# A change to a kernel

A Trainium2 kernel in Tile. Each change is traced through the code before it is run; then its result is given, and at the end why.

## The inputs

The reference program's inputs, by name, type and shape:

~~~text
x: float32 [4096, 512]
adj: int32 [4096, 4096]
L0_gnn_WQ: float32 [512, 512]
L0_gnn_WK: float32 [512, 512]
L0_gnn_WV: float32 [512, 512]
L0_gnn_we: float32 [1, 64]
L0_gnn_be: float32 [1]
L1_gnn_W_self: float32 [512, 512]
L1_gnn_b_self: float32 [512]
L1_gnn_W_nb: float32 [512, 512]
L1_gnn_b_nb: float32 [512]
L1_gnn_W_comb: float32 [1024, 512]
L1_gnn_b_comb: float32 [512]
~~~

## The kernel

This version passes the check below. Parts that the changes do not touch are left out, as marked.

~~~python
from contextlib import ExitStack
import concourse.bass as bass
import concourse.tile as tile
from concourse import mybir
from concourse.bass import ds, ts
from concourse.masks import make_identity
from concourse._compat import with_exitstack
F32 = mybir.dt.float32
BF16 = mybir.dt.bfloat16
I32 = mybir.dt.int32
AF = mybir.ActivationFunctionType
ALU = mybir.AluOpType
# ... lines 13 to 15 left out
P = 128
D = 512
NC = D // P
H = 8
HD = D // H
# ... lines 21 to 25 left out
    st = pool.tile([P, n, 6], F32, tag="ln_st", name="ln_st")
# ... lines 27 to 69 left out
):
    nc = tc.nc
    N = x.shape[0]
    KT = N // P
# ... lines 74 to 82 left out
    dram = ctx.enter_context(tc.tile_pool(name="dram", bufs=1, space=DRAM))
# ... lines 84 to 94 left out
    with ExitStack() as l0:
# ... lines 96 to 98 left out
        e_all = rpool.tile([P, KT, H], F32, tag="e_all", name="e_all")
        with ExitStack() as pa:
# ... lines 101 to 105 left out
            def load_x(b):
                xt = ap.tile([P, TB, D], F32, tag="xt", name="xt")
                nc.sync.dma_start(
                    xt, x[ds(b * TB * P, TB * P), :].rearrange("(t p) f -> p t f", p=P)
# ... lines 110 to 113 left out
            for name, w in (("wq", wqT), ("wk", wkT), ("wv", wvT)):
                t = wp.tile([P, NC, D], F32, tag=name, name=name)
                nc.sync.dma_start(t, w.rearrange("(c p) f -> p c f", p=P))
                ws.append(t)
# ... lines 118 to 126 left out
            for b in range(NB):
# ... lines 128 to 166 left out
                for t in range(TB):
                    pm = psm.tile([P, H, HD], F32, tag="pm", name="pv")
# ... lines 169 to 183 left out
                    pe = pse.tile([P, H], F32, tag="pe", name="pe")
# ... lines 185 to 196 left out
        with ExitStack() as pb:
            bp = pb.enter_context(tc.tile_pool(name="b", bufs=2))
            b3 = pb.enter_context(tc.tile_pool(name="b3", bufs=3))
# ... lines 200 to 228 left out
            def compare(u, s, hf):
                S, m = u["S"][s], u["m"][s]
                hd = b3.tile([P, HALF], BF16, tag="hd", name="hd")
                nc.vector.tensor_scalar(
                    hd, S[:, ts(hf, HALF)], m[:, 1:2], TIE, ALU.subtract, ALU.is_ge
                )
                u["hd"][s, hf] = hd
            def scores(u, j):
# ... lines 237 to 247 left out
                for s in range(2):
                    h = 4 * g + 2 * pr + s
                    nc.scalar.activation(
                        u["S"][s][:, ts(j, CH)],
# ... lines 252 to 256 left out
            def rowmax(u, hf):
                for s in range(2):
                    S, m = u["S"][s], u["m"][s]
                    nc.vector.tensor_tensor_reduce(
                        out=S[:, ts(hf, HALF)],
                        in0=S[:, ts(hf, HALF)],
# ... lines 263 to 283 left out
            def values(u, k, hT):
# ... lines 285 to 297 left out
                if gi == NG - 1:
# ... lines 299 to 304 left out
                    if pr == 1 and s == 1:
                        xo = bp.tile([P, 2 * P], F32, tag="xo", name="xo")
                        nc.vector.scalar_tensor_tensor(
                            xo, u["o"], 1.0 / H, u["xg"], ALU.mult, ALU.add
# ... lines 309 to 314 left out
            for ti in range(len(tiles) + 1):
                for pr in range(2):
                    u = None
                    if ti < len(tiles):
# ... lines 319 to 324 left out
                        u = {
                            "at": (g, qt, pr), "qT": qT, "xg": xg, "am": am, "o": o,
                            "S": [b3.tile([P, N], F32, tag="S", name="S") for _ in range(2)],
# ... lines 328 to 364 left out
    with ExitStack() as l1:
# ... lines 366 to 372 left out
        with ExitStack() as pf:
# ... lines 374 to 380 left out
            with tc.tile_pool(name="foldtmp", bufs=1) as ft:
                for k, (wT, bias, dst) in enumerate(((wselfT, bself, wS), (wnbT, bnb, wN))):
                    wt = ft.tile([P, NC, D], F32, tag="wt", name="wt")
                    nc.sync.dma_start(wt, wT.rearrange("(c p) f -> p c f", p=P))
                    wc = ft.tile([P, NC, D], F32, tag="wc", name="wc")
                    nc.sync.dma_start(wc, wcomb[ts(k, D), :].rearrange("(c p) f -> p c f", p=P))
                    bc = ft.tile([P, NC], F32, tag="bc", name="bc")
                    nc.sync.dma_start(bc, bias.rearrange("(c p) -> p c", p=P))
                    bw = ft.tile([P, NC, P], F32, tag="bw", name="bw")
                    for c in range(NC):
                        nc.vector.tensor_copy(bw[:, c, :], bc[:, c : c + 1].to_broadcast([P, P]))
                    for i in range(NC):
                        pm = psm.tile([P, D], F32, tag="pm", name="pmw")
                        for c in range(NC):
                            nc.tensor.matmul(
                                pm, wt[:, c, ts(i, P)], wc[:, c, :],
                                start=(c == 0), stop=(c == NC - 1),
                            )
                        nc.scalar.copy(dst[:, i, :], pm)
                    pm = psm.tile([P, D], F32, tag="pm", name="pmb")
                    for c in range(NC):
                        nc.tensor.matmul(
                            pm, bw[:, c, :], wc[:, c, :], start=(c == 0), stop=(c == NC - 1)
                        )
                    nc.vector.tensor_tensor(bb, pm, bb, ALU.add)
            fq = pf.enter_context(tc.tile_pool(name="f2", bufs=2))
            for qt in range(KT):
                xt = fq.tile([P, 1, D], F32, tag="xt", name="xt1")
                nc.sync.dma_start(xt[:, 0, :], x1_d[ts(qt, P), :])
                xn = fq.tile([P, 1, D], F32, tag="xn", name="xn1")
                layernorm(nc, fq, xt, xn, 1)
                pt = pst.tile([P, NC, P], F32, tag="pt", name="pt1")
                for c in range(NC):
                    nc.tensor.transpose(pt[:, c, :], xn[:, 0, ts(c, P)], ident)
                hT = fq.tile([P, NC, P], F32, tag="hT", name="hT1")
                nc.scalar.activation(hT, pt, AF.Relu)
                pg = psm.tile([P, D], F32, tag="pm", name="pg")
                pr_ = psm.tile([P, D], F32, tag="pm", name="pr")
                for dst, w in ((pg, wN), (pr_, wS)):
                    for c in range(NC):
                        nc.tensor.matmul(
                            dst, hT[:, c, :], w[:, c, :], start=(c == 0), stop=(c == NC - 1)
                        )
                split3(nc, fq, pg, Gs[:, qt, 0, :], Gs[:, qt, 1, :], Gs[:, qt, 2, :], [P, D])
                nc.vector.tensor_tensor(R[:, qt, :], pr_, bb, ALU.add)
        with ExitStack() as pc:
            cp = pc.enter_context(tc.tile_pool(name="c", bufs=3))
            psc = pc.enter_context(tc.tile_pool(name="psc", bufs=2, space=PSUM))
            for qt in range(KT):
                mT = cp.tile([P, KT, P], BF16, tag="mT1", name="mT1")
                nc.sync.dma_start(mT, mT_d[qt])
                x1 = cp.tile([P, D], F32, tag="x1", name="x1")
                nc.sync.dma_start(x1, x1_d[ts(qt, P), :])
                pa_ = psc.tile([P, D], F32, tag="agg", name="agg")
                for kt in range(KT):
                    for t in range(3):
                        nc.tensor.matmul(
                            pa_, mT[:, kt, :], Gs[:, kt, t, :],
                            start=(kt == 0 and t == 0), stop=(kt == KT - 1 and t == 2),
                        )
                y = cp.tile([P, D], F32, tag="y", name="y")
                nc.vector.scalar_tensor_tensor(
                    y, pa_, rdeg[:, qt : qt + 1], R[:, qt, :], ALU.mult, ALU.add
                )
                nc.vector.scalar_tensor_tensor(y, y, 0.0, x1, ALU.max, ALU.add)
                nc.gpsimd.dma_start(out[ts(qt, P), :], y)
SEG = 256
NPL = 4096 // SEG
LIST = 24
LEV = 4
BINS = 32
META = 64
M_L = 1
M_PEN = M_L + LIST
M_DEG = M_L + 2 * LIST
KR = D + 1
M_LN = M_DEG + 1
M_RD = M_LN + 2
ROW = D + META
M_X = ROW
ROWX = ROW + D
VKX = D + ROWX
VK = D + KR
CAPS = (24, 15, 14, 13, 12, 12, 12, 11, 11, 11, 10, 10, 10, 10, 9, 9,
        9, 9, 9, 8, 8, 8, 8, 8, 7, 7, 7, 7, 6, 6, 6, 5)
GRP = 4
VTILE = 14
LISTV = CAPS[VTILE]
FIRST = 4
GMAX = 10
DENSE = 8
Q32 = 32
HOTS = 6
STEEP = 512
MAGIC = 0x5F3759DF
def stats_of(nc, pool, x, mv):
    st = pool.tile([P, 6], F32, tag="st_s", name="st_s")
    nc.vector.bn_stats(st, x)
    nc.vector.bn_aggr(mv, st)
def newton(nc, pool, v, r, n, steps):
    c = pool.tile([P, n], F32, tag="nw_c", name="nw_c")
    for _ in range(steps):
        nc.vector.tensor_tensor(c, r, r, ALU.mult)
        nc.vector.tensor_tensor(c, c, v, ALU.mult)
        nc.vector.tensor_scalar(c, c, -0.5, 1.5, ALU.mult, ALU.add)
        nc.vector.tensor_tensor(r, r, c, ALU.mult)
@with_exitstack
def sparse_path(
    ctx, tc, x, adj, wqT, wkT, wvT, we, be, wselfT, bself, wnbT, bnb, wcomb, bcomb, out
):
    nc = tc.nc
    N = x.shape[0]
    KT = N // P
    TB = 2
    NB = KT // TB
    dram = ctx.enter_context(tc.tile_pool(name="sdram", bufs=1, space=DRAM))
    K_d = dram.tile([N + P, VKX], F32, tag="K_d", name="K_d")
    G_d = dram.tile([N + P, D], F32, tag="G_d", name="G_d")
    W_d = dram.tile([DENSE, P, 2, P], I32, tag="W_d", name="W_d")
    X1_d = dram.tile([N, 2, D], F32, tag="X1_d", name="X1_d")
    cp = ctx.enter_context(tc.tile_pool(name="sconst", bufs=1))
    ident = cp.tile([P, P], F32, tag="sid", name="sid")
    make_identity(nc, ident)
    identb = cp.tile([P, P], BF16, tag="sidb", name="sidb")
    beb = cp.tile([P, 1], F32, tag="sbe", name="sbe")
    hio = cp.tile([P, H], F32, tag="hio", name="hio")
    nc.gpsimd.iota(hio, [[1, H]], base=0, channel_multiplier=0, allow_small_or_imprecise_dtypes=True)
    ones = cp.tile([P, 1 + P // 2], F32, tag="s1", name="s1")
    nc.vector.memset(ones, 1.0)
    flags = cp.tile([P, KT], F32, tag="flags", name="flags")
    nc.vector.memset(flags, 0.0)
    nfl = [0]
    def flag_col():
        nfl[0] += 1
        return flags[:, nfl[0] - 1 : nfl[0]]
    perm = cp.tile([P, KT], I32, tag="perm", name="perm")
    sat = [sum(CAPS[:r]) for r in range(KT)]
    sidx = cp.tile([P, sum(CAPS)], I32, tag="sidx", name="sidx")
    smeta = cp.tile([P, KT, 8], F32, tag="smeta", name="smeta")
    cnts = cp.tile([P, KT], F32, tag="cnts", name="cnts")
    bb = cp.tile([P, D], F32, tag="sbb", name="sbb")
    wp = ctx.enter_context(tc.tile_pool(name="sw", bufs=1))
    EARLY_V = list(range(1, KT - 1, 2))
    late_v = [t for t in range(KT) if t not in EARLY_V]
    RING = 3
    SOON = 5
    BESIDE = 11
    room = wp.tile([P, KT * D], F32, tag="hT_R", name="room")
    HALF_R = KT * D // 2
    def hT(t):
        if t in EARLY_V:
            at = EARLY_V.index(t) % RING * D
        else:
            k = late_v0.index(t)
            at = (RING + k) * D if k < SOON else HALF_R + (k - SOON) * D
        return room[:, at : at + D].rearrange("p (c q) -> p c q", q=P)
    late_v0 = list(late_v)
    END_R = HALF_R + (len(late_v) - SOON) * D
    spare = [
        room[:, at : at + N // 2]
        for at in (HALF_R - N, HALF_R - N // 2, END_R)
    ]
    assert (RING + SOON) * D <= HALF_R - N and END_R + N // 2 <= KT * D
    F = room[:, 0:HALF_R].rearrange("p (c f) -> p c f", f=D)
    def load_fold(k):
        nc.sync.dma_start(
            F[:, ds(2 * k * NC, NC), :],
            (wselfT, wnbT)[k].rearrange("(c p) f -> p c f", p=P),
        )
        nc.sync.dma_start(
            F[:, ds((2 * k + 1) * NC, NC), :],
# ... lines 552 to 561 left out
    with ExitStack() as pa:
# ... lines 563 to 572 left out
        st = [dict() for _ in range(KT)]
# ... lines 574 to 577 left out
        def load_adj(t):
            halves = []
            for j in range(2):
# ... lines 581 to 586 left out
                halves.append(at)
# ... lines 588 to 636 left out
        def pads():
            for c in range(0, VKX, D):
                w = min(D, VKX - c)
                nc.gpsimd.dma_start(K_d[N : N + P, c : c + w], zero[:, 0:w])
            nc.gpsimd.memset(past, float(N))
            nc.gpsimd.dma_start(K_d[N : N + P, 2 * D : 2 * D + 1], past)
# ... lines 643 to 664 left out
        def masks(t, j):
# ... lines 666 to 670 left out
            st[t].setdefault("mk", []).append(mk)
# ... lines 672 to 722 left out
        def keys_out(t):
            ks = ap.tile([P, D], F32, tag="ks", name="ks")
            nc.vector.scalar_tensor_tensor(
                ks.rearrange("p (h d) -> p h d", h=H),
                st[t]["pk"].rearrange("p (h d) -> p h d", h=H), HD**-0.5,
                web.unsqueeze(1).to_broadcast([P, H, HD]), ALU.mult, ALU.add,
            )
            nc.gpsimd.dma_start(K_d[ts(t, P), D : 2 * D], ks)
# ... lines 731 to 734 left out
        def values_out(t, pv, pool, eng, vs=None):
            if vs is None:
                vs = pool.tile([P, D], F32, tag="gs", name="vs")
            nc.scalar.activation(vs, pv, AF.Copy, scale=1.0 / H)
            return eng.dma_start(K_d[ts(t, P), 0:D], vs)
# ... lines 740 to 751 left out
        def decode(t0, n):
# ... lines 753 to 815 left out
            nc.gpsimd.dma_start(
                K_d[ds(t0 * P, n * P), 2 * D + M_L : D + ROW].rearrange("(t p) f -> p t f", p=P),
# ... lines 818 to 834 left out
        for t in range(KT):
            on(load_x, t + 2 * XB)
            on(load_adj, t + 2)
            if t < FROM_X:
                nc.sync.dma_start(K_d[ts(t, P), D + M_X : VKX], st[t]["x"])
# ... lines 840 to 888 left out
            if t - 1 in BATCHES[1:]:
                if decoding:
                    decode_some(99)
                k = BATCHES.index(t - 1)
# ... lines 893 to 895 left out
        for b in range(4):
            n = (KT - FROM_X) * P // 4
            nc.sync.dma_start(
                K_d[ds(FROM_X * P + b * n, n), D + M_X : VKX], x[ds(FROM_X * P + b * n, n), :]
            )
        for t in late_v[SOON:]:
            nc.sync.dma_start(K_d[ts(t, P), 0:D], zero)
        load_w("wq", wqT, "w_a")
        nc.sync.dma_start(bb, bcomb.rearrange("(o d) -> o d", o=1).to_broadcast([P, D]))
        for b, bias in zip(bcs, (bself, bnb)):
# ... lines 906 to 909 left out
        def make_values(n):
            for t in late_v[:n]:
                made.append((t, values(t, psm)))
            del late_v[:n]
        def more_values(n):
            make_values(n - len(made))
            for t, pv in made:
                at = END_R + len(written) % 4 * D
                written.append(values_out(t, pv, None, nc.gpsimd, room[:, at : at + D]))
# ... lines 919 to 937 left out
        rf = rk.tile([P, 2, KT], F32, tag="r_f", name="r_f")
        nc.vector.tensor_copy(rf, ri)
        ohp = rk.tile([P, KT, P], BF16, tag="r_ohp", name="r_ohp")
        HK = 30
        for t in range(HK, KT):
            nc.gpsimd.tensor_scalar(ohp[:, t, :], pio, rf[:, 0, t : t + 1], None, ALU.is_equal)
        ohr = rk.tile([P, KT, KT], F32, tag="r_tot", name="r_ohr")
        nc.vector.tensor_tensor(
            ohr, rf[:, 1, :].unsqueeze(2).to_broadcast([P, KT, KT]),
            pio[:, 0:KT].unsqueeze(1).to_broadcast([P, KT, KT]), ALU.is_equal,
        )
        nc.vector.tensor_tensor(
            ohp[:, 0:HK, :], rf[:, 0, 0:HK].unsqueeze(2).to_broadcast([P, HK, P]),
            pio.unsqueeze(1).to_broadcast([P, HK, P]), ALU.is_equal,
        )
        make_values(1)
        tk = rk.tile([P, KT, 2, KT], BF16, tag="r_acc", name="r_tk")
        nc.scalar.activation(tk[:, :, 0, :], ohr, AF.Copy, scale=pcol)
        nc.scalar.dma_start(
            K_d[0:N, 2 * D : 2 * D + 1].rearrange("(t p) o -> p t o", p=P), degc.unsqueeze(2)
        )
        nc.vector.tensor_tensor(
            tk[:, :, 1, :], ohr, pio[:, 0:KT].unsqueeze(2).to_broadcast([P, KT, KT]), ALU.mult
        )
        pp = psm.tile([P, 2, KT], F32, tag="pm", name="r_pm")
        for t in range(KT):
            nc.tensor.matmul(
                pp, ohp[:, t, :], tk[:, t], start=(t == 0), stop=(t == KT - 1)
            )
        more_values(3)
        decode_some(99)
        words_top(KT - 2)
        p0 = rk.tile([P, KT], F32, tag="r_p0", name="r_p0")
        nc.vector.tensor_copy(p0, pp[:, 0, :])
        nc.vector.scalar_tensor_tensor(perm, pp[:, 1, :], float(P), p0, ALU.mult, ALU.add)
        words_top(KT - 1)
        decoding = decode(BATCHES[-2], KT - BATCHES[-2])
        decode_some(99)
        more_values(BESIDE - 6)
    po = ctx.enter_context(ExitStack())
    gp = po.enter_context(tc.tile_pool(name="sg", bufs=4))
    with ExitStack() as pb:
        bp = pb.enter_context(tc.tile_pool(name="sb", bufs=2))
        xp = pb.enter_context(tc.tile_pool(name="sbx", bufs=8))
        psq = pb.enter_context(tc.tile_pool(name="spsq", bufs=2, space=PSUM))
        pst = pb.enter_context(tc.tile_pool(name="spst2", bufs=2, space=PSUM))
        psm = pb.enter_context(tc.tile_pool(name="spsm2", bufs=3, space=PSUM))
        psk = pb.enter_context(tc.tile_pool(name="spsk", bufs=1, space=PSUM))
        pb.enter_context(tc.manual_schedule())
        def gather(dst, src, idx, at=0):
            last[0] = nc.gpsimd.indirect_dma_start(
                out=dst, out_offset=None, in_=src,
                in_offset=bass.IndirectOffsetOnAxis(ap=idx, axis=0), element_offset=at,
            )
            if at:
                beyond.append(last[0])
                for w in written:
                    tc.declare_no_dep(last[0].ins, w.ins, reason="other columns")
        beyond = []
        def put_rows(dst, r, src):
            if puts and puts[-1] is last[0]:
                nc.gpsimd.memset(gap, 0.0)
            new = nc.gpsimd.indirect_dma_start(
                out=dst, out_offset=bass.IndirectOffsetOnAxis(ap=perm[:, r : r + 1], axis=0),
                in_=src, in_offset=None,
            )
            for old in puts:
                tc.declare_no_dep(new.ins, old.ins, reason="disjoint rows")
            puts.append(new)
            last[0] = new
        epsb, epsh, three = (cp.tile([P, 1], F32, tag=f"c{k}", name="c") for k in range(3))
        for c, v in ((epsb, EPS), (epsh, -0.5 * EPS), (three, 1.5)):
            nc.gpsimd.memset(c, v)
        puts, last = [], [None]
        gap = cp.tile([P, 1], F32, tag="gap", name="gap")
        def transposed(src):
            pt = pst.tile([P, NC, P], F32, tag="tr", name="tr")
            for c in range(NC):
                nc.tensor.transpose(pt[:, c, :], src[:, ts(c, P)], ident)
            return pt
        st = [dict() for _ in range(KT)]
        def rows(r):
            if r in wide:
                k = (wide.index(r) - len(wide)) % OWNS
                own = big[:, OWN0 + k * VKX : OWN0 + (k + 1) * VKX]
                gather(own, K_d[:, :], perm[:, r : r + 1])
                km = own[:, D:VKX]
                st[r]["own"] = own
            else:
                km = xp.tile([P, ROWX], F32, tag="km", name="km", bufs=8)
                gather(km, K_d[:, :], perm[:, r : r + 1], D)
            st[r].update(km=km, xg=km[:, M_X:ROWX])
        def query_norm(r):
            s = st[r]
            nc.scalar.copy(
                sidx[:, sat[r] : sat[r] + CAPS[r]], s["km"][:, D + M_L : D + M_L + CAPS[r]]
            )
            nc.scalar.copy(smeta[:, r, :], s["km"][:, D + M_DEG : D + M_DEG + 8])
            s["hq"] = bp.tile([P, D], F32, tag="hn", name="hq")
            nc.scalar.activation(
                s["hq"], s["xg"], AF.Relu, bias=smeta[:, r, M_LN + 1 - M_DEG : M_LN + 2 - M_DEG],
                scale=smeta[:, r, M_LN - M_DEG : M_LN + 1 - M_DEG],
            )
        def query_turn(r):
            st[r]["hqp"] = transposed(st[r]["hq"])
        def query_copy(r):
            s = st[r]
            s["hqT"] = bp.tile([P, NC, P], F32, tag="hqT", name="hqT")
            nc.scalar.copy(s["hqT"], s["hqp"])
        def query(r):
            s = st[r]
            s["q"] = psq.tile([P, D], F32, tag="q", name="q")
            project(s["q"], s["hqT"], ws["wq"])
        def key_gathers(r):
            S = CAPS[r]
            tiles = [(st[r]["km"][:, 0:D].unsqueeze(1), 0, 1)]
            todo = []
            for g0 in range(1, S, GRP):
                g = min(GRP, S - g0)
                if r in fused:
                    kv = big[:, ds(others(r) + (g0 - 1) * VK, g * VK)].rearrange(
                        "p (g d) -> p g d", d=VK
                    )
                    for i in range(g):
                        todo.append((kv[:, i, :], K_d[:, :], sidx[:, ds(sat[r] + g0 + i, 1)]))
                    tiles.append((kv[:, :, D:], g0, g))
                    continue
                kg = gp.tile([P, GRP, KR], F32, tag="kg", name="kg")
                for i in range(g):
                    todo.append((kg[:, i, :], K_d[:, :], sidx[:, ds(sat[r] + g0 + i, 1)], D))
                tiles.append((kg[:, :g, :], g0, g))
            st[r]["kg"] = tiles
            return todo
        def value_gathers(r):
            s = st[r]
            s["o"] = xp.tile([P, D], F32, tag="o", name="o", bufs=3)
            return [(s["o"][:, ts(h, HD)], V_h, s["vi"][:, h : h + 1]) for h in range(H)]
        V_h = K_d.rearrange("n (a d) -> (n a) d", d=HD)
        def own_values(r):
            s = st[r]
            if r in wide:
                s["o"] = s["own"][:, 0:D]
            else:
                s["o"] = xp.tile([P, D], F32, tag="o", name="o", bufs=3)
                gather(s["o"], K_d[:, :], perm[:, r : r + 1])
        def scores(r, within):
            s = st[r]
            sc = bp.tile([P, LIST, H], F32, tag="sc", name="sc", bufs=1)
            for kk, g0, g in s["kg"]:
                pr = bp.tile([P, GRP, D], F32, tag="pr", name="pr", bufs=1)
                nc.vector.tensor_tensor(
                    pr[:, :g, :], s["q"].unsqueeze(1).to_broadcast([P, g, D]), kk[:, :, 0:D], ALU.mult
                )
                if g0 and r == turns[-1]:
                    within()
                    within = lambda: None
                nc.vector.tensor_reduce(
                    sc[:, g0 : g0 + g, :],
                    pr[:, :g, :].rearrange("p g (h d) -> p g h d", h=H), AX.X, ALU.add,
                )
                if g0:
                    within()
                    within = lambda: None
            s["sc"] = sc
        def ranks(r, a=None, b=None):
            if a is None and r == turns[0]:
                a = 4
            for kk, g0, g in st[r]["kg"][1:][a:b]:
                nc.scalar.copy(sidx[:, ds(sat[r] + g0, g)], kk[:, :, D])
        def winners(r):
            s = st[r]
            S = CAPS[r]
            sc = s["sc"]
            idf = s["km"][:, D + M_L : D + M_L + LIST]
            pen = s["km"][:, D + M_PEN : D + M_PEN + LIST]
            nc.vector.tensor_tensor(
                sc[:, :S, :], sc[:, :S, :], pen[:, :S].unsqueeze(2).to_broadcast([P, S, H]),
                ALU.add,
            )
            m = bp.tile([P, H], F32, tag="m", name="m")
            nc.vector.tensor_reduce(
                m, sc[:, :S, :].rearrange("p s h -> p h s"), AX.X, ALU.max
            )
            mb = m.unsqueeze(1).to_broadcast([P, S, H])
            if r in fused:
                best = psk.tile([P, LISTV, H], F32, tag="best", name="best")[:, :S, :]
                nc.vector.scalar_tensor_tensor(
                    best, sc[:, :S, :], -TIE, mb, ALU.add, ALU.is_ge,
                    accum_out=cnts[:, r : r + 1],
                )
                for k in range(1, S):
                    nc.vector.copy_predicated(
                        s["o"].rearrange("p (h d) -> p h d", h=H),
                        best[:, k, :].bitcast(I32).unsqueeze(2).to_broadcast([P, H, HD]),
                        big[:, ds(others(r) + (k - 1) * VK, D)].rearrange(
                            "p (h d) -> p h d", h=H
                        ),
                    )
                return
            nc.vector.scalar_tensor_tensor(
                sc[:, :S, :], sc[:, :S, :], -TIE, mb, ALU.add, ALU.is_ge,
                accum_out=cnts[:, r : r + 1],
            )
            nc.vector.tensor_tensor(
                sc[:, :S, :], sc[:, :S, :], idf[:, :S].unsqueeze(2).to_broadcast([P, S, H]),
                ALU.mult,
            )
            win = bp.tile([P, H], F32, tag="win", name="win")
            nc.vector.tensor_reduce(
                win, sc[:, :S, :].rearrange("p s h -> p h s"), AX.X, ALU.add
            )
            nc.vector.tensor_scalar(win, win, float(N - 1), float(VKX // HD), ALU.min, ALU.mult)
            vi = xp.tile([P, H], I32, tag="vi", name="vi")
            nc.vector.tensor_tensor(vi, win, hio, ALU.add)
            s["vi"] = vi
        def layer1_xo(r):
            s = st[r]
            s["xo"] = xp.tile([P, D], F32, tag="xo", name="xo", bufs=2)
            nc.vector.tensor_tensor(s["xo"], s["xg"], s["o"], ALU.add)
            nc.sync.dma_start(X1_d[ts(r, P), 0, :], s["xo"])
        def layer1_stats(r, by_vector=False):
            s = st[r]
            if "xo" not in s:
                layer1_xo(r)
            xo = s["xo"]
            if not by_vector:
                q = bp.tile([P, 8], F32, tag="q1", name="q1", bufs=3)
                junk = bp.tile([P, D], F32, tag="hn1", name="hn1", bufs=3)
                nc.scalar.activation(junk, xo, AF.Copy, scale=-1.0 / D, accum_out=q[:, 0:1])
                nc.scalar.activation(junk, xo, AF.Square, bias=q[:, 0:1], accum_out=q[:, 1:2])
                nc.scalar.activation(q[:, 2:3], q[:, 1:2], AF.Sqrt, bias=epsb, scale=1.0 / D)
                nc.scalar.activation(q[:, 3:4], q[:, 1:2], AF.Identity, bias=epsh, scale=-0.5 / D)
                s.update(xo=xo, sq=q, hn=junk)
                return
            mv = bp.tile([P, 2], F32, tag="mv1", name="mv1")
            stats_of(nc, bp, xo, mv)
            v = bp.tile([P, 1], F32, tag="v1", name="v1")
            nc.vector.tensor_scalar(v, mv[:, 1:2], EPS, None, ALU.add)
            rs = bp.tile([P, 1], F32, tag="rs1", name="rs1")
            nc.scalar.activation(rs, v, AF.Sqrt)
            s.update(xo=xo, mv=mv, v=v, rs=rs)
        def layer1_inverse(r):
            q = st[r]["sq"]
            nc.vector.reciprocal(q[:, 4:5], q[:, 2:3])
        def layer1_norm(r):
            s = st[r]
            if "sq" in s:
                xo, q = s["xo"], s["sq"]
                nc.scalar.activation(q[:, 5:6], q[:, 4:5], AF.Square)
                nc.scalar.activation(q[:, 5:6], q[:, 5:6], AF.Identity, bias=three, scale=q[:, 3:4])
                nc.scalar.activation(q[:, 6:7], q[:, 4:5], AF.Copy, scale=q[:, 5:6])
                nc.scalar.activation(q[:, 7:8], q[:, 6:7], AF.Copy, scale=q[:, 0:1])
                nc.scalar.activation(s["hn"], xo, AF.Relu, bias=q[:, 7:8], scale=q[:, 6:7])
                return
            xo, mv, v, rs = (s[k] for k in ("xo", "mv", "v", "rs"))
            nc.vector.reciprocal(rs, rs)
            newton(nc, bp, v, rs, 1, 1)
            nb = bp.tile([P, 1], F32, tag="nb1", name="nb1")
            nc.vector.scalar_tensor_tensor(nb, mv[:, 0:1], -1.0, rs, ALU.mult, ALU.mult)
            hn = bp.tile([P, D], F32, tag="hn1", name="hn1", bufs=3)
            nc.scalar.activation(hn, xo, AF.Relu, bias=nb, scale=rs)
            s["hn"] = hn
        def layer1_turn(r):
            st[r]["hnp"] = transposed(st[r]["hn"])
        def layer1_copy(r):
            s = st[r]
            s["hT1"] = bp.tile([P, NC, P], F32, tag="hT1", name="hT1")
            nc.scalar.copy(s["hT1"], s["hnp"])
        def layer1(r):
            s = st[r]
            s["pg"] = psm.tile([P, D], F32, tag="pm", name="pg")
            project(s["pg"], s["hT1"], wN)
            if plan["layer1"][r] < KT - 2:
                s["pr"] = own_product(s, open_=True)
            else:
                owed.append(r)
        def own_product(s, mine=None, open_=False):
            pr = psm.tile([P, D], F32, tag="pm", name="pr")
            nc.tensor.matmul(pr, rows3, bb3, start=True, stop=False)
            for c in range(NC):
# ... lines 1218 to 1237 left out
        def last_row():
            rows_used[0] += 1
            return gsl[(rows_used[0] - 1) // GRP][:, (rows_used[0] - 1) % GRP]
# ... lines 1241 to 1258 left out
        def load_bias():
            for k in range(2):
# ... lines 1261 to 1265 left out
                fbs.append(fb)
        fbs = []
        biased = []
        def fold(k, i):
            pm = psm.tile([P, D], F32, tag="pm", name="pmw")
            if i < NC:
                left = F[:, ds(2 * k * NC, NC), ts(i, P)]
            else:
                left = fbs[k].rearrange("p (c q) -> p c q", q=P)
            project(pm, left, F[:, ds((2 * k + 1) * NC, NC), :])
            if i < NC:
                nc.scalar.copy((wS, wN)[k][:, i, :], pm)
            else:
                biased.append(pm)
        bb3 = bb[0 : 3 * Q32, 0 : D // 2].bitcast(BF16)
        rows3 = ones[0 : 3 * Q32, 1:].bitcast(BF16)
        def fold_bias():
            for pm in biased:
                nc.vector.tensor_tensor(bb, pm, bb, ALU.add)
            same = bp.tile([P, D], BF16, tag="hn", name="same")
            for k in range(3):
                for last in range(k + 1):
                    mine = ts(k, Q32)
                    nc.vector.tensor_copy(same[mine, :], bb[mine, :])
                    if last < k:
                        nc.vector.tensor_tensor(bb[mine, :], bb[mine, :], same[mine, :], ALU.subtract)
            nc.vector.tensor_copy(bb3, same[0 : 3 * Q32, :])
        between = {
            1: [(1, i) for i in range(NC)], 2: [(0, i) for i in range(NC)],
            3: [(1, NC), (0, NC)],
        }
        hots = [(r, k) for r in range(DENSE) for k in range(CAPS[r] - 1)]
        hot_now, summed, words_out = [], [], []
        def word_codes(r):
            n = CAPS[r] - 1
            code = bp.tile([P, 3, LIST], F32, tag="code", name="code")[:, :, 0:n]
            of = sidx[:, ds(sat[r] + 1, n)]
            ci = code[:, 2, :].bitcast(I32)
            nc.vector.tensor_scalar(ci, of, SEG - 1, None, ALU.bitwise_and)
            nc.vector.tensor_scalar(code[:, 0, :], ci, float(-STEEP), None, ALU.mult)
            nc.vector.tensor_scalar(ci, of, 8, None, ALU.logical_shift_right)
            nc.vector.tensor_scalar(
                code[:, 1, :].bitcast(I32), ci, float(2**23), float(127 * 2**23), ALU.mult, ALU.add
            )
            st[r]["code"] = code
        def hot_some(i):
            for _ in range(HOTS // 2):
                if i < FIRST or not hots or pos[hots[0][0]] >= i:
                    break
                if hot_now and hot_now[-1][0] != hots[0][0]:
                    break
                r, k = hots.pop(0)
                if k == 0:
                    word_codes(r)
                code = st[r]["code"]
                one = bp.tile([P, SEG], BF16, tag="hot", name="hot", bufs=HOTS)
                nc.scalar.activation(one, ramp, AF.Square, bias=code[:, 0, k : k + 1])
                nc.scalar.activation(one, one, AF.Relu, bias=code[:, 1, k : k + 1], scale=-1.0)
                hot_now.append((r, k, one))
        def hot_product():
            if not hot_now:
                return
            acc = psm.tile([P, D], F32, tag="pm", name="words")[:, 0:SEG]
            last_one = hot_now[-1][2]
            for r, k, one in hot_now:
                if one is hot_now[0][2] and k:
                    nc.tensor.matmul(acc, ident, st[r]["wg"], start=True, stop=False)
                nc.tensor.matmul(acc, identb, one, start=(k == 0), stop=one is last_one)
            summed.append((r, k, acc))
            hot_now.clear()
        def words_copy():
            for r, k, acc in summed:
                st[r]["wg"] = bp.tile([P, SEG], F32, tag="wst", name="wg", bufs=1)
                nc.scalar.copy(st[r]["wg"], acc)
        def words_turn():
            for r, k, acc in summed:
                if k < CAPS[r] - 2:
                    continue
                pt = pst.tile([P, NC, P], F32, tag="tr", name="tr")
                for h in range(2):
                    nc.tensor.transpose(pt[:, h, :], st[r]["wg"][:, ts(h, P)], ident)
                wi = bp.tile([P, 2, P], I32, tag="wst", name="wi", bufs=1)
                nc.scalar.copy(wi, pt[:, 0:2, :])
                nc.sync.dma_start(W_d[r], wi)
            summed.clear()
        def dense_mask(s):
            mk = mks[s % 3]
            for a, b in ((0, DENSE - 1), (DENSE - 1, DENSE)):
                nc.vector.tensor_scalar(
                    mk[:, a:b].rearrange("p r h q -> p r (h q)").bitcast(I32), wT[:, a:b, 0:SEG],
                    30 - s, 0x40000000, ALU.logical_shift_left, ALU.bitwise_and,
                )
            masks[s] = mk
        masks = {}
        ramp = bp.tile([P, SEG], BF16, tag="ramp", name="ramp", bufs=1)
        nc.gpsimd.iota(
            ramp, [[STEEP, SEG]], base=0, channel_multiplier=0, allow_small_or_imprecise_dtypes=True
        )
        fused, apart = list(range(VTILE, KT)), list(range(VTILE))
        last_tiles, ahead = fused[-4:], fused[-8:-4]
        turns = [apart[0], apart[1], ahead[0], apart[2], ahead[1], apart[3], ahead[2], fused[0]]
        turns += [apart[4], ahead[3]]
        turns += [r for pair in zip(apart[5:], fused[1:-8]) for r in pair] + last_tiles
        pos = {r: p for p, r in enumerate(turns)}
        OWN0 = (LISTV - 1) * VK
        OWNS = (KT * D - OWN0) // VKX
        wide = [r for r in fused[:-8] if pos[r] > 14]
        big = room
        def others(r):
            if r in ahead:
                return HALF_R
            return (CAPS[fused[-9]] - 1) * VK if r in last_tiles and r % 2 == 0 else 0
        plan = {k: {} for k in ("value", "stats", "turn", "layer1", "move")}
        ready, tail = [], []
        for r in turns:
            p = pos[r]
            if r in fused:
                ready.append((p + 1, p, r))
            else:
                v = p + 3 if p + 2 > FIRST and turns[p + 2] in apart else p + 2
                plan["value"][r] = v
                ready.append((v + 1, p, r))
        i = 0
        while ready:
            ripe = sorted(e for e in ready if e[0] <= i)
            for e in ripe[: 2 if i >= KT - 4 else 1]:
                ready.remove(e)
                r = e[2]
                plan["stats"][r] = i
                plan["turn"][r] = t = i if i >= KT - 2 else i + 1
                if t + 1 < KT - 1:
                    plan["layer1"][r] = t + 1
                    plan["move"][r] = t + 2
                else:
                    tail.append(r)
            i += 1
        def on(step, i):
            if 0 <= i < KT:
                return step(turns[i])
            return []
        def late(step, kind, i, *args):
            out_ = []
            for r in turns:
                if plan[kind].get(r) == i:
                    out_ += step(r, *args) or []
            return out_
        def tail_turn(r):
            k = tail.index(r)
            at = HALF_R + TAIL0 + k * D
            st[r]["hT1"] = room[:, at : at + D].rearrange("p (c q) -> p c q", q=P)
            nc.scalar.copy(st[r]["hT1"], st[r]["hnp"])
        def tail_product(r):
            s = st[r]
            s["pg"] = psm.tile([P, D], F32, tag="pm", name="pg")
            project(s["pg"], s["hT1"], wN)
        def tail_move(r):
            s = st[r]
            s["gs"] = last_row()
            nc.scalar.copy(s["gs"], s["pg"])
            keep(r)
        TAIL0 = KT * D // 2 - len(tail) * D
        for i in range(-5, KT):
            if i == -3:
                load_fold(0)
            if i == 0:
                load_bias()
                nc.gpsimd.memset(rows3, 0.0)
                for k in range(3):
                    nc.gpsimd.memset(rows3[k * Q32 : k * Q32 + 1, :], 1.0)
            if i == KT - 1:
                wT = wp.tile([P, DENSE, SEG + 2], I32, tag="w_a", name="wT")
                nc.sync.dma_start(
                    wT[:, :, 0:SEG], W_d.rearrange("r p h q -> p r (h q)")
                )
            if i == 1:
                wS = wp.tile([P, NC, D], F32, tag="w_b", name="swS")
                wN = bp.tile([P, NC, D], F32, tag="swN", name="swN", bufs=1)
            a, b = on(key_gathers, i), late(value_gathers, "value", i)
            while a or b:
                for q, n in ((a, max(1, round(len(a) / max(1, len(b))))), (b, 1)):
                    for g in q[:n]:
                        gather(*g)
                    del q[:n]
            on(rows, i + 5)
            if i == 0:
                for k, t in enumerate(late_v):
                    vs = xp.tile([P, D], F32, tag="xo", name="vs", bufs=2)
                    w = values_out(t, values(t, psm), None, nc.sync, vs)
                    for g in beyond:
                        tc.declare_no_dep(w.ins, g.ins, reason="other columns")
                    written.append(w)
                    if k < 4:
                        ranks(turns[0], k, k + 1)
                late_v.clear()
            words_copy()
            late(layer1_move, "move", i)
            on(query_copy, i + 2)
            late(layer1_copy, "layer1", i)
            early = [r for r in tail if plan["turn"][r] == i - 1]
            for r in early:
                tail_turn(r)
            if i >= 0 and turns[i] in fused:
                own_values(turns[i])
# ... lines 1469 to 1484 left out
            if i >= 0:
                scores(turns[i], within)
            if i == KT - 2:
                gsl = [gp.tile([P, GRP, D], F32, tag="kg", name="gs") for _ in range(2)]
# ... lines 1489 to 1498 left out
        before, at_end = ([r for r in tail if plan["turn"][r] == k] for k in (KT - 1, KT))
# ... lines 1500 to 1522 left out
        while r < KT:
            e = r
            while e < KT and CAPS[e] == CAPS[r]:
                e += 1
            nc.vector.tensor_scalar(
                over[:, r:e], smeta[:, r:e, 0], float(CAPS[r] - 1), 256.0, ALU.is_gt, ALU.mult
            )
            r = e
        nc.vector.tensor_scalar(cnts, cnts, float(H), 256.0, ALU.not_equal, ALU.mult)
# ... lines 1532 to 1536 left out
        fps = psk.tile([P, LISTV, H], F32, tag="best", name="fps")[0:1, 0, 0:1]
# ... lines 1538 to 1541 left out
        mks = [gp.tile([P, DENSE, 2, P], F32, tag="kg", name="mk") for _ in range(2)]
# ... lines 1543 to 1546 left out
    with ExitStack() as pd:
        kp = pd.enter_context(tc.tile_pool(name="sdk", bufs=4))
# ... lines 1549 to 1554 left out
        mks.append(kp.tile([P, DENSE, 2, P], F32, tag="mk", name="mk", bufs=1))
        def dense_keys(s):
            gk = kp.tile([P, 2, D], F32, tag="gk", name="gk")
            nc.sync.dma_start(
                gk, G_d[ds(s * SEG, SEG), :].rearrange("(h p) f -> p h f", p=P)
            )
            keys[s] = gk
        def dense_sum(*planes):
            todo = [(s, h, r) for s in planes for h in range(2) for r in range(DENSE)]
            if len(planes) > 1:
                todo.sort(key=lambda shr: shr[2])
            for s, h, r in todo:
# ... lines 1567 to 1577 left out
        def finish(r, acc, by, x1):
# ... lines 1579 to 1581 left out
            done.append((r, y))
# ... lines 1583 to 1602 left out
        ahead, late3 = 2, NPL - 3
        for s in range(ahead + 1):
            dense_keys(s)
        for s in range(ahead):
            dense_sum(s)
        s = ahead
# ... lines 1609 to 1611 left out
        for r in range(DENSE, KT):
            n = CAPS[r] - 1
# ... lines 1614 to 1616 left out
            gg = room[:, ds((r - DENSE) % 3 * GMAX * D, GMAX * D)].rearrange("p (n f) -> p n f", f=D)
            for i in range(n):
                gather(gg[:, i, :], G_d[:, :], sidx[:, ds(sat[r] + i + 1, 1)])
# ... lines 1620 to 1646 left out
def program(arrays):
# ... lines 1648 to 1653 left out
    args.append(
# ... lines 1655 to 1676 left out
~~~

## The check

Each version is built for the chip and then run in the instruction-level simulator with its race detector on. The run must end, and the outputs must be finite and agree with the reference within bounds. A version can fail by a data race, a semaphore race, a deadlock, NaN or inf, wrong values, a read of memory that it has not written, or a refusal by the build. The simulator fills memory that was never written with NaN and refuses most reads of bytes that still belong to an earlier tile. Tile gives a tile its slot at its first write; tiles of one tag take their slots in the order in which the code first writes them, while other ready work may be reordered; a deadlock over slots is found when the kernel is built.

## Change 1, to the kernel above

~~~diff
--- before.py
+++ after.py
@@ -1064,7 +1064,8 @@
                     continue
                 kg = gp.tile([P, GRP, KR], F32, tag="kg", name="kg")
                 for i in range(g):
-                    todo.append((kg[:, i, :], K_d[:, :], sidx[:, ds(sat[r] + g0 + i, 1)], D))
+                    n = 32 if r == 0 and g0 + i >= 16 else P
+                    todo.append((kg[0:n, i, :], K_d[:, :], sidx[0:n, ds(sat[r] + g0 + i, 1)], D))
                 tiles.append((kg[:, :g, :], g0, g))
             st[r]["kg"] = tiles
             return todo
~~~

### Trace

1. The diff has one hunk, in `key_gathers`. It adds `n = 32 if r == 0 and g0 + i >= 16 else P`, and the append now uses `kg[0:n, i, :]` as destination and `sidx[0:n, ...]` as index. Touched: tag `kg` in pool `gp` (bufs=4), the index tile `sidx`, and the row source `K_d`. No PSUM, semaphore or tile shape changes.

2. Which gathers shrink? For r = 0, `CAPS[0]` is 24, so `range(1, 24, 4)` gives g0 = 1, 5, 9, 13, 17, 21 with g = 4, 4, 4, 4, 4, 3. At g0 = 1, the columns are 1 to 4, all with n = 128. At g0 = 13, columns 13, 14, 15 keep 128, and i = 3 (column 16) has n = 32. At g0 = 17 all four have n = 32; at g0 = 21 all three do. That is 8 short gathers. For r = 1 and later, n = P, unchanged. r = 0 is in `apart`, not in `fused`, so it takes this branch.

3. Is the short operand legal? `kg[0:32, i, :]` is 32 partitions by KR = 513 elements from partition 0; `sidx[0:32, c:c+1]` has 32 indices. `gather` passes them to `nc.gpsimd.indirect_dma_start` with `element_offset=D`. The Trainium skill assigns indirect DMA to GPSIMD, and the operand reaches partitions through dim 0. Nothing printed refuses it. Shapes agree, so this point closes.

4. Do the readers shrink as well? `tiles.append((kg[:, :g, :], g0, g))` is unchanged and still exposes all 128 partitions. In `scores`, `nc.vector.tensor_tensor(pr[:, :g, :], ..., kk[:, :, 0:D], ALU.mult)` reads 128 partitions. In `ranks`, `nc.scalar.copy(sidx[:, ds(sat[r] + g0, g)], kk[:, :, D])` also reads 128. So for column 16, partitions 32 to 127 are read in both places.

5. Who else writes those bytes under this tile? The `kg` tile is created just above the loop, and the only printed writes to it are the gathers in `todo`. There is no memset on `kg` in `key_gathers`. The other `kg`-tag tiles (`gs`, `mk`) are made later, at `KT - 2` or after the loop. The bytes of partitions 32 to 127 therefore have no writer in this tile.

6. Could valid data remain from before? `turns[0]` is `apart[0]` = 0, so r = 0 is the first user of `kg`. Its tiles g0 = 1, 5, 9, 13 take the four slots for the first time. In the g0 = 13 tile, the strip i = 3, partitions 32 to 127, holds either never-written bytes or bytes of tiles from the pools closed before `gp` opened. Tile g0 = 17 then takes the slot of an earlier r = 0 tile: its partitions 32 to 127 hold that tile's keys for all four columns. Tile g0 = 21 repeats this for three columns.

7. Might the penalty make the unread lanes harmless? Sorted rows could mean lanes 32 to 127 have at most 16 list entries, and `winners` adds `pen` to `sc`. That addition follows the read in `scores`; a penalty cannot undo NaN, and the checker objects to the read itself. The intent of the change does not close the point.

8. Which read is met first? At i = 0 the loop over `late_v` calls `ranks(turns[0], k, k + 1)` for k below 4; k = 3 selects `kg[1:][3]`, the g0 = 13 tile, and copies `kk[:, :, D]` for four columns on ScalarE. `scores(0, ...)` on VectorE reads the same tile's columns 0 to 511. Either order, the read covers column 16, partitions 32 to 127. No race is needed: it holds on every schedule.

9. Does the slot rotation gain a deadlock? Each `kg` tile still has a first write (column g0 with n = 32 or 128), and releases still follow `scores` and `ranks`. The number of gathers is the same, so nothing new waits. `put_rows` and `written` dependencies are untouched.

10. Weighing: one fault, certain on every schedule, is the read of partitions 32 to 127 of columns 16 to 23 that no gather of r = 0 writes. The g0 = 17 tile in any case reads another tile's bytes. The forecast is a refused read of unwritten or foreign data.

Verdict before the run: it reads memory that it has not written, or goes out of bounds (chance of passing: 4 in 100).

### Result

The version read memory that it had not written, or went out of bounds.

~~~text
RuntimeError: Attempt to read data for sbuf tensor kg_3005 (id: 526) accessed memory that's potentially conflicting with
  - top_169 (line 627, id: 41)
~~~

## Trying a fix

Steps 6 and 8 found it: kg_3005 is a `kg` tile, and top_169 is an earlier owner of bytes its short gathers leave unwritten. The repair must supply padding-row contents, in gather order for the slots, and flag truncated lists.

~~~diff
--- before.py
+++ after.py
@@ -986,4 +986,9 @@
         pb.enter_context(tc.manual_schedule())
         def gather(dst, src, idx, at=0):
+            n = idx.shape[0]
+            if n < P:
+                nc.gpsimd.memset(dst[n:P, 0:D], 0.0)
+                nc.gpsimd.memset(dst[n:P, D:KR], float(N))
+                dst = dst[0:n, :]
             last[0] = nc.gpsimd.indirect_dma_start(
                 out=dst, out_offset=None, in_=src,
@@ -1065,6 +1070,6 @@
                 kg = gp.tile([P, GRP, KR], F32, tag="kg", name="kg")
                 for i in range(g):
-                    n = 32 if r == 0 and g0 + i >= 16 else P
-                    todo.append((kg[0:n, i, :], K_d[:, :], sidx[0:n, ds(sat[r] + g0 + i, 1)], D))
+                    n = 64 if r == 0 and g0 + i >= 16 else P
+                    todo.append((kg[:, i, :], K_d[:, :], sidx[0:n, ds(sat[r] + g0 + i, 1)], D))
                 tiles.append((kg[:, :g, :], g0, g))
             st[r]["kg"] = tiles
@@ -1530,4 +1535,7 @@
             )
             r = e
+        nc.vector.tensor_scalar(
+            over[64:P, 0:1], smeta[64:P, 0:1, 0], 15.0, 256.0, ALU.is_gt, ALU.mult
+        )
         nc.vector.tensor_scalar(cnts, cnts, float(H), 256.0, ALU.not_equal, ALU.mult)
         nc.vector.tensor_tensor(over, over, cnts, ALU.max)
~~~

Every lane of columns 16 to 23 is written: zeros and rank N match what `pads` stores. Each memset sits beside its gather, so the order of first writes over the four slots stays. The bound of 64 leaves room for lists longer than 16 and gives an aligned upper half; `over` flags any longer list beyond it. The remaining risk is a row order within tile 0 that is not by degree, or a form the build refuses. Chance of passing: 77 in 100.

The patched version passed the check.

The pass confirms that the upper partitions of the eight short strips are now written before they are read, in a slot order that builds; it was not run on a chip. This cures the fault. It gives up part of the narrowing, 64 partitions instead of 32, and adds sixteen memsets. That 64 suffices, and that `over` triggers a fallback, rests on left-out lines. No run tested the new `over` line alone.

## Why change 1 failed

The rule that decides the case comes from the check: most reads of bytes that still belong to an earlier tile are refused, whatever a later step does with the values. Before the change, each gather of `key_gathers` into a `kg` tile wrote `kg[:, i, :]` on all 128 partitions, as many as `scores` and `ranks` read. After it, the eight short gathers leave partitions 32 to 127 of their columns unwritten, and the readers still take all 128.

On a chip, the failing version would take stale bytes as keys and, through `ranks`, as row numbers in `sidx`. Whether the penalty hides the scores depends on row contents that the printed lines do not give.

The trace in hindsight. Steps 4 and 5 decided it, and step 2's count of 8 short gathers (1 + 4 + 3) holds. The message settles step 6's open choice for the reported read: the bytes belonged to another tensor, not to memory never written. It does not say whether the copy in `ranks` or the multiply in `scores` read first, which step 8 also left open. Step 7's doubt about the penalty stays open too: the patched version supplies the padding row's values and flags longer lists, so its pass does not show that 32 partitions were enough.

To carry over. When a change narrows the partitions that a gather writes, check that every later read of that tile is narrowed alike or that something else fills the remaining partitions first.
